# A change to a kernel

A Trainium2 kernel in Tile for eight cores. Each change is traced through the code before it is run; then its result is given, and at the end why.

## The inputs

From the reference program:

~~~python
kernel_name = 'mk_decoder_postln_d1_seqx_r4_1c386c'
~~~

The reference program's inputs, by name, type and shape, before any split over the cores:

~~~text
x: bfloat16 [16, 256, 256]
ctx_1024: bfloat16 [16, 256, 256]
L0_attn_Wq: bfloat16 [256, 256]
L0_attn_bq: bfloat16 [256]
L0_attn_Wk: bfloat16 [256, 256]
L0_attn_bk: bfloat16 [256]
L0_attn_Wv: bfloat16 [256, 256]
L0_attn_bv: bfloat16 [256]
L0_attn_Wo: bfloat16 [256, 256]
L0_attn_bo: bfloat16 [256]
L0_attn_pos_bias: bfloat16 [16, 1023]
L0_xattn_igate_kernel: bfloat16 [768, 4]
L0_xattn_igate_bias: bfloat16 [4]
L0_xattn_fgate_kernel: bfloat16 [768, 4]
L0_xattn_fgate_bias: bfloat16 [4]
L0_xattn_outnorm_scale: bfloat16 [256]
L0_ffn_w_gate: bfloat16 [1024, 256]
L0_ffn_w_up: bfloat16 [1024, 256]
L0_ffn_w_down: bfloat16 [256, 1024]
~~~

## The kernel

This version passes the check below. Lines that stand in the diff are not repeated here, as marked.

~~~python
# ... lines 1 to 16 stand in the diff
    out = outs[0]
    from contextlib import ExitStack
    es = ExitStack()
    with es:
        cst = es.enter_context(tc.sbuf_pool(name="cst", bufs=1))
        wk = es.enter_context(tc.sbuf_pool(name="wk", bufs=2))
        sm = es.enter_context(tc.sbuf_pool(name="sm", bufs=4))
# ... lines 24 to 40 stand in the diff
            wn[n] = w
# ... lines 42 to 63 stand in the diff
            SP.dma_start(out=gk[:, :, k, :], in_=ins[f"L0_xattn_{n}_kernel"][:, :].rearrange("(c p) h -> p c h", p=128))
# ... lines 65 to 131 stand in the diff
        wT = {}
        def w_trans(n, e):
            w = cst.tile([128, 2, 256], BF, name="t" + n)
            transpose4([wn[n][:, ob, ib * 128:(ib + 1) * 128] for ib in range(2) for ob in range(2)], w[:], e)
# ... lines 136 to 155 stand in the diff
                t = b * 2 + q
# ... lines 157 to 172 stand in the diff
                    t = g * 2 + q
                    for ib in range(2):
                        c0 = q * 256 + ib * 128
# ... lines 176 to 288 stand in the diff
            for sb in range(2):
                reg = gp[:, sb * 8:(sb + 1) * 8]
                s0 = c0 + sb * 128
                for c in range(6):
                    src = cT if c < 4 else x1T
                    T.matmul(reg, lhsT=src[:, c % 2, s0:s0 + 128], rhs=gk[:, (c + 2) % 6, :, :].rearrange("p a h -> p (a h)"),
                             start=(c == 0), stop=False)
                T.matmul(reg, lhsT=ones[:, :128], rhs=gbr[:], start=False, stop=True)
# ... lines 297 to 302 stand in the diff
            S.activation(ee[:], af[:], AF.Exp, scale=-1.0)
            ll = sm.tile([128, 2, 4], F32, name="ll", tag="ll")
# ... lines 305 to 316 stand in the diff
            M = sm.tile([4, 256], BF, name="M", tag="M")
# ... lines 318 to 396 stand in the diff
            m1 = sm.tile([128, 1], F32, name="fm1", tag="fm1")
            V.tensor_scalar(m1[:], mx[:], 1e-5, 1.0 / 127.0, op0=OP.max, op1=OP.mult)
            sc = sm.tile([128, 1], F32, name="fsc", tag="fsc")
            V.reciprocal(sc[:], m1[:])
# ... lines 401 to 426 stand in the diff
            V.tensor_scalar(m2[:], mu[:], kp[:], 1e-5, op0=OP.mult, op1=OP.max)
            m3 = sm.tile([128, 1], F32, name="m3", tag="m3")
            V.tensor_scalar(m3[:], m2[:], 1.0 / 127.0, None, op0=OP.mult)
            r3 = sm.tile([128, 1], F32, name="r3", tag="r3")
# ... lines 431 to 470 stand in the diff
~~~

## The check

Each version is built for the chip and then run in the instruction-level simulator with its race detector on. The run must end, and the outputs must be finite and agree with the reference within bounds. A version can fail by a data race, a semaphore race, a deadlock, NaN or inf, wrong values, a read of memory that it has not written, or a refusal by the build. The simulator fills memory that was never written with NaN and refuses most reads of bytes that still belong to an earlier tile. Tile gives a tile its slot at its first write; tiles of one tag take their slots in the order in which the code first writes them, while other ready work may be reordered; a deadlock over slots is found when the kernel is built.

## Change 1, to the kernel above

~~~diff
--- before.py
+++ after.py
@@ -1,16 +1,39 @@
 from concourse import bass, mybir
-from concourse.masks import make_identity
 AF = mybir.ActivationFunctionType
 OP = mybir.AluOpType
 AX = mybir.AxisListType
 BF = mybir.dt.bfloat16
 F16 = mybir.dt.float16
 F32 = mybir.dt.float32
+U16 = mybir.dt.uint16
 CORES = ("core_a", "core_b", "hbm")
 MAGIC = 1536.0
-SHIFT = 40.0
+SHIFT = 50.0
 def input_shard_spec():
     return {"x": (CORES, None, None), "ctx_1024": (CORES, None, None)}
+def chain(*gens):
+    for g in gens:
+        yield from g
+def weave(*lanes):
+    lanes = [list(l) for l in lanes]
+    while lanes:
+        for l in list(lanes):
+            for _ in range(l[1]):
+                try:
+                    next(l[0])
+                except StopIteration:
+                    lanes.remove(l)
+                    break
+def lead(main, *others):
+    others = [list(o) for o in others]
+    for _ in main:
+        for o in list(others):
+            for _ in range(o[1]):
+                try:
+                    next(o[0])
+                except StopIteration:
+                    others.remove(o)
+                    break
 def kernel(tc, ins, outs):
     nc = tc.nc
     V, S, G, T, SP = nc.vector, nc.scalar, nc.gpsimd, nc.tensor, nc.sync
@@ -24,17 +47,18 @@
         ps = es.enter_context(tc.psum_pool(name="ps", bufs=2))
         def big():
             return ps.tile([128, 1024], F32, tag="big", name="big")
-        def acc():
-            return ps.tile([128, 512], F32, tag="acc", name="acc")
+        def acc(dt=F32):
+            return ps.tile([128, 512 if dt == F32 else 1024], dt, tag="acc", name="acc", bufs=3)
         def obank():
-            return ps.tile([128, 512], F32, tag="ob", name="ob")
-        def trt(dt=BF):
-            return ps.tile([128, 1024], dt, tag="acc", name="tr")
-        S.preload_act_table_set("natural_log_exp_and_others")
+            return ps.tile([128, 512], F32, tag="ob", name="ob", bufs=1)
+        yo = cst.tile([128, 4, 256], BF, name="yo")
+        every = [cst.tile([128, 8, 256], BF, name=f"every{t}") for t in range(4)]
+        cc = es.enter_context(tc.collective(replica_groups=[list(range(8))], shared_outs=[e[:] for e in every], sems=4))
+        es.enter_context(tc.manual_schedule(engines={V.engine, S.engine, T.engine, G.engine}))
         xt = cst.tile([128, 4, 256], BF, name="xt")
         SP.dma_start(out=xt[:], in_=ins["x"][:, :, :].rearrange("b (t p) d -> p (b t) d", p=128))
         wn = {}
-        row = {}
+        wrow = {}
         def load_w(n, e):
             w = cst.tile([128, 2, 256], BF, name="n" + n)
             e.dma_start(out=w[:], in_=ins["L0_attn_" + n][:, :].rearrange("(o p) i -> p o i", p=128))
@@ -42,22 +66,35 @@
         def load_row(n, e):
             r = cst.tile([1, 256], BF, name="r" + n)
             e.dma_start(out=r[:], in_=ins["L0_attn_" + n][:].rearrange("(o d) -> o d", o=1))
-            row[n] = r
+            wrow[n] = r
         load_w("Wq", S)
         load_w("Wk", SP)
-        load_row("bq", G)
-        load_row("bk", G)
+        bqk = cst.tile([4, 128], BF, name="bqk")
+        S.dma_start(out=bqk[0:2, :], in_=ins["L0_attn_bq"][:].rearrange("(o d) -> o d", o=2))
+        SP.dma_start(out=bqk[2:4, :], in_=ins["L0_attn_bk"][:].rearrange("(o d) -> o d", o=2))
+        S.preload_act_table_set("natural_log_exp_and_others")
         load_w("Wv", S)
-        load_row("bv", G)
         hank = cst.tile([128, 16, 384], BF, name="hank")
         pb = ins["L0_attn_pos_bias"][:, :]
-        for g in range(4):
+        def load_hank(g):
             src = bass.AP(pb.tensor, pb.offset + g * 4 * 1023, [[1, 128], [1023, 4], [1, 384]])
             SP.dma_start(out=hank[:, g * 4:(g + 1) * 4, :], in_=src)
-        load_w("Wo", SP)
-        load_row("bo", G)
+        load_row("bv", SP)
+        load_hank(0)
+        load_hank(1)
+        load_hank(2)
         cx = cst.tile([128, 4, 256], BF, name="cx")
         SP.dma_start(out=cx[:], in_=ins["ctx_1024"][:, :, :].rearrange("b (t p) d -> p (b t) d", p=128))
+        load_hank(3)
+        fwn = {}
+        def load_ffn(n):
+            shp = [128, 8, 256] if n != "w_down" else [128, 2, 1024]
+            w = cst.tile(shp, BF, name="n" + n)
+            SP.dma_start(out=w[:], in_=ins["L0_ffn_" + n][:, :].rearrange("(o p) i -> p o i", p=128))
+            fwn[n] = w
+        load_ffn("w_gate")
+        load_w("Wo", SP)
+        load_row("bo", SP)
         gk = cst.tile([128, 6, 2, 4], BF, name="gk")
         gbr = cst.tile([1, 8], BF, name="gbr")
         for k, n in enumerate(("igate", "fgate")):
@@ -65,67 +102,65 @@
             SP.dma_start(out=gbr[:, k * 4:(k + 1) * 4], in_=ins[f"L0_xattn_{n}_bias"][:].rearrange("(o h) -> o h", o=1))
         osr = cst.tile([1, 256], BF, name="osr")
         SP.dma_start(out=osr[:], in_=ins["L0_xattn_outnorm_scale"][:].rearrange("(o d) -> o d", o=1))
-        fwn = {}
-        for n in ("w_gate", "w_up"):
-            w = cst.tile([128, 8, 256], BF, name="n" + n)
-            SP.dma_start(out=w[:], in_=ins["L0_ffn_" + n][:, :].rearrange("(o p) i -> p o i", p=128))
-            fwn[n] = w
-        w = cst.tile([128, 2, 1024], BF, name="nw_down")
-        SP.dma_start(out=w[:], in_=ins["L0_ffn_w_down"][:, :].rearrange("(o p) i -> p o i", p=128))
-        fwn["w_down"] = w
-        def band(t, n, op, fill, base, pat, cm, init=0.0):
+        load_ffn("w_up")
+        load_ffn("w_down")
+        def band(t, op, fill, base, pat, cm, init=0.0):
             G.memset(t, init)
             G.affine_select(out=t, in_=t, compare_op=op, fill=fill, base=base, pattern=pat, channel_multiplier=cm)
         ident = cst.tile([128, 128], BF, name="ident")
-        band(ident[:], 128, OP.not_equal, 1.0, 0, [[-1, 128]], 1)
-        ones = cst.tile([1, 512], BF, name="ones")
-        V.memset(ones[:], 1.0)
+        band(ident[:], OP.not_equal, 1.0, 0, [[-1, 128]], 1)
         anti = cst.tile([128, 128], BF, name="anti")
-        band(anti[:], 128, OP.not_equal, 1.0, -127, [[1, 128]], 1)
-        hmask = cst.tile([128, 2, 1], F32, name="hmask")
+        band(anti[:], OP.not_equal, 1.0, -127, [[1, 128]], 1)
+        hmask = cst.tile([128, 2], F32, name="hmask")
         idv = ident[:, :].rearrange("p (a e c) -> p a e c", e=2, c=16)
         for e in range(2):
-            V.tensor_reduce(hmask[:, e, :], idv[:, :, e, :], axis=AX.XY, op=OP.add)
+            V.tensor_reduce(hmask[:, e:e + 1], idv[:, :, e, :], axis=AX.XY, op=OP.add)
         shift = cst.tile([128, 1], F32, name="shift")
         V.memset(shift[:], -SHIFT)
         magic = cst.tile([128, 1], F32, name="magic")
         V.memset(magic[:], MAGIC)
+        mmagic = cst.tile([128, 1], F32, name="mmagic")
+        V.memset(mmagic[:], -MAGIC)
+        ones = cst.tile([1, 128], BF, name="ones")
+        V.memset(ones[:], 1.0)
         Va = cst.tile([128, 4, 16, 17], BF, name="Va")
         V.memset(Va[:], 1.0)
         Ca = cst.tile([128, 4, 4, 65], BF, name="Ca")
-        V.memset(Ca[:], 1.0)
         mhalf = cst.tile([128, 8], F32, name="mhalf")
-        V.memset(mhalf[:], -0.5)
         onesf = cst.tile([128, 128], F32, name="onesf")
-        V.memset(onesf[:], 1.0)
         onesb = cst.tile([128, 1], BF, name="onesb")
-        V.memset(onesb[:], 1.0)
         identh = cst.tile([128, 128], F16, name="identh")
-        G.tensor_copy(identh[:], ident[:])
         identf = cst.tile([128, 128], F32, name="identf")
-        G.tensor_copy(identf[:], ident[:])
         cmask = cst.tile([128, 128], BF, name="cmask")
-        band(cmask[:], 128, OP.is_ge, 1e30, 0, [[1, 128]], -1)
         triu = cst.tile([128, 128], F32, name="triu")
-        band(triu[:], 128, OP.is_ge, 0.0, 0, [[1, 128]], -1, init=1.0)
         selp = cst.tile([4, 4, 128], BF, name="selp")
-        band(selp[:], 128, OP.not_equal, 1.0, 0, [[-1, 4], [0, 128]], 1)
         cen = cst.tile([128, 128], BF, name="cen")
-        V.memset(cen[:], 0.0)
-        for k in range(2):
-            V.memset(cen[k * 64:(k + 1) * 64, k * 64:(k + 1) * 64], -1.0 / 64)
-        V.tensor_tensor(cen[:], cen[:], ident[:], op=OP.add)
+        def late_consts():
+            G.memset(Ca[:], 1.0)
+            G.memset(mhalf[:], -0.5)
+            G.memset(onesf[:], 1.0)
+            G.memset(onesb[:], 1.0)
+            G.tensor_copy(identh[:], ident[:])
+            G.tensor_copy(identf[:], ident[:])
+            band(cmask[:], OP.is_ge, 1e30, 0, [[1, 128]], -1)
+            band(triu[:], OP.is_ge, 0.0, 0, [[1, 128]], -1, init=1.0)
+            band(selp[:], OP.not_equal, 1.0, 0, [[-1, 4], [0, 128]], 1)
+            G.memset(cen[:], 0.0)
+            for k in range(2):
+                G.memset(cen[k * 64:(k + 1) * 64, k * 64:(k + 1) * 64], -1.0 / 64)
+            G.tensor_tensor(cen[:], cen[:], ident[:], op=OP.add)
         def evac(dst, src, eng):
             if eng is S:
                 S.copy(dst, src)
             else:
                 eng.tensor_copy(dst, src)
         def transpose4(src_blocks, dst, eng):
-            t = trt()
+            t = acc(BF)
             n = len(src_blocks)
             for i, sblk in enumerate(src_blocks):
                 T.transpose(t[:, i * 128:(i + 1) * 128], sblk, ident[:])
             evac(dst, t[:, :n * 128].rearrange("p (a b) -> p a b", b=dst.shape[-1]), eng)
+        late_consts()
         xT = cst.tile([128, 2, 512], BF, name="xT")
         for ib in range(2):
             transpose4([xt[:, t, ib * 128:(ib + 1) * 128] for t in range(4)], xT[:, ib:ib + 1, :], V if ib else S)
@@ -136,20 +171,27 @@
             wT[n] = w
         w_trans("Wq", V)
         w_trans("Wk", S)
+        bt = acc(BF)
+        T.transpose(bt[:, 0:4], bqk[:, :], ident[:4, :4])
+        bcol = cst.tile([128, 4], F32, name="bcol")
+        V.tensor_copy(bcol[:], bt[:, 0:4])
+        bq4 = cst.tile([128, 2], F32, name="bq4")
+        V.tensor_scalar(bq4[:], bcol[:, 0:2], 0.25, None, op0=OP.mult)
+        bk1 = cst.tile([128, 2], F32, name="bk1")
+        V.tensor_scalar(bk1[:], bcol[:, 2:4], hmask[:, 1:2], None, op0=OP.mult)
         QT = cst.tile([128, 2, 512], BF, name="QT")
         KT = cst.tile([128, 2, 2, 512], BF, name="KT")
-        def qk_proj(db):
+        def q_proj(db):
             a = acc()
             for ib in range(2):
-                T.matmul(a[:], lhsT=wT["Wq"][:, ib, db * 128:(db + 1) * 128], rhs=xT[:, ib, :], start=(ib == 0), stop=False)
-            T.matmul(a[:], lhsT=row["bq"][:, db * 128:(db + 1) * 128], rhs=ones[:], start=False, stop=True)
-            S.activation(QT[:, db, :], a[:], AF.Copy, scale=0.25)
+                T.matmul(a[:], lhsT=wT["Wq"][:, ib, db * 128:(db + 1) * 128], rhs=xT[:, ib, :], start=(ib == 0), stop=(ib == 1))
+            S.activation(QT[:, db, :], a[:], AF.Identity, scale=0.25, bias=bq4[:, db:db + 1])
+        def k_proj(db):
             a = acc()
             for ib in range(2):
-                T.matmul(a[:], lhsT=wT["Wk"][:, ib, db * 128:(db + 1) * 128], rhs=xT[:, ib, :], start=(ib == 0), stop=False)
-            T.matmul(a[:], lhsT=row["bk"][:, db * 128:(db + 1) * 128], rhs=ones[:], start=False, stop=True)
-            V.tensor_scalar(KT[:, 0, db, :], a[:], hmask[:, 0, :], None, op0=OP.mult)
-            V.tensor_scalar(KT[:, 1, db, :], a[:], hmask[:, 1, :], None, op0=OP.mult)
+                T.matmul(a[:], lhsT=wT["Wk"][:, ib, db * 128:(db + 1) * 128], rhs=xT[:, ib, :], start=(ib == 0), stop=(ib == 1))
+            V.tensor_scalar(KT[:, 0, db, :], a[:], bcol[:, 2 + db:3 + db], hmask[:, 0:1], op0=OP.add, op1=OP.mult)
+            S.activation(KT[:, 1, db, :], a[:], AF.Identity, scale=hmask[:, 1:2], bias=bk1[:, db:db + 1])
         def v_proj(b):
             a = acc()
             for q in range(2):
@@ -157,16 +199,16 @@
                 reg = a[:, q * 256:(q + 1) * 256]
                 for ib in range(2):
                     T.matmul(reg, lhsT=xT[:, ib, t * 128:(t + 1) * 128], rhs=wT["Wv"][:, ib, :], start=(ib == 0), stop=False)
-                T.matmul(reg, lhsT=ones[:, :128], rhs=row["bv"][:], start=False, stop=True)
+                T.matmul(reg, lhsT=ones[:, :128], rhs=wrow["bv"][:], start=False, stop=True)
             V.tensor_copy(Va[:, b * 2:b * 2 + 2, :, 0:16], a[:].rearrange("p (t h d) -> p t h d", d=16, t=2))
-        qk_proj(0)
-        w_trans("Wv", V)
-        v_proj(0)
+        q_proj(0)
+        k_proj(0)
         cT = cst.tile([128, 2, 512], BF, name="cT")
         osb = cst.tile([128, 256], F32, name="osb")
         def ctx_setup():
             for ib in range(2):
                 transpose4([cx[:, t, ib * 128:(ib + 1) * 128] for t in range(4)], cT[:, ib:ib + 1, :], V)
+                yield
             for g in range(2):
                 a = acc()
                 for q in range(2):
@@ -176,113 +218,160 @@
                         T.matmul(a[:, c0:c0 + 128], lhsT=cT[:, ib, t * 128:(t + 1) * 128], rhs=cen[:], start=True, stop=True,
                                  skip_group_check=True)
                 V.tensor_copy(Ca[:, g * 2:g * 2 + 2, :, 0:64], a[:].rearrange("p (t h d) -> p t h d", d=64, t=2))
+                yield
             a = acc()
             T.matmul(a[:, :256], lhsT=ones[:, :128], rhs=osr[:], start=True, stop=True)
             V.tensor_copy(osb[:], a[:, :256])
+            yield
         wqT = {}
         wmean = {}
-        def ffn_weights():
-            for n in ("w_gate", "w_up", "w_down"):
-                wf = fwn[n]
-                flat = wf[:, :, :].rearrange("p a b -> p (a b)")
-                ab = wk.tile([128, 2048], BF, name="ab", tag="ab", bufs=1)
-                V.tensor_scalar(ab[:].bitcast(mybir.dt.uint16), flat.bitcast(mybir.dt.uint16), 0x7FFF, None, op0=OP.bitwise_and)
-                a = acc()
-                for c in range(16):
-                    T.matmul(a[:, 0:1], lhsT=ab[:, c * 128:(c + 1) * 128], rhs=onesb[:, 0:1], start=(c == 0), stop=(c == 15))
-                cs = sm.tile([128, 1], F32, name="wcs")
-                V.tensor_copy(cs[:], a[:, 0:1])
-                T.matmul(a[:, 4:5], lhsT=onesf[:], rhs=cs[:], start=True, stop=True)
-                m = cst.tile([128, 1], F32, name="m" + n)
-                V.tensor_scalar(m[:], a[:, 4:5], 1.0 / 262144.0, 1e-5, op0=OP.mult, op1=OP.max)
-                sc = cst.tile([128, 1], F32, name="s" + n)
-                V.reciprocal(sc[:], m[:])
-                r16 = wk.tile([128, 2048], F16, name="r16", tag="r16", bufs=1)
-                G.tensor_scalar(r16[:], flat, sc[:], MAGIC, op0=OP.mult, op1=OP.add)
-                r17 = wk.tile([128, 2048], F16, name="r17", tag="r17", bufs=1)
-                G.tensor_scalar(r17[:], r16[:], MAGIC + 1, MAGIC - 1, op0=OP.min, op1=OP.max)
-                nb = 2 if n != "w_down" else 8
-                wt = cst.tile([128, nb, 2048 // nb], BF, name="q" + n)
-                wtf = wt[:, :, :].rearrange("p a b -> p (a b)")
-                for g in range(2):
-                    t = trt(F16)
-                    for j in range(8):
-                        if n != "w_down":
-                            c0 = j * 256 + g * 128
-                        else:
-                            ib, ob = divmod(g * 8 + j, 2)
-                            c0 = ob * 1024 + ib * 128
-                        T.transpose(t[:, j * 128:(j + 1) * 128], r17[:, c0:c0 + 128], identh[:])
-                    V.tensor_scalar(wtf[:, g * 1024:(g + 1) * 1024], t[:], -MAGIC, None, op0=OP.add)
-                wqT[n] = wt
-                wmean[n] = m
+        r17s = {}
+        def ffn_scale(n):
+            flat = fwn[n][:, :, :].rearrange("p a b -> p (a b)")
+            ab = wk.tile([128, 2048], BF, name="ab", tag="ab", bufs=1)
+            V.tensor_scalar(ab[:].bitcast(U16), flat.bitcast(U16), 0x7FFF, None, op0=OP.bitwise_and)
+            yield
+            a = acc()
+            for c in range(16):
+                T.matmul(a[:, 0:1], lhsT=ab[:, c * 128:(c + 1) * 128], rhs=onesb[:, 0:1], start=(c == 0), stop=(c == 15))
+            cs = sm.tile([128, 1], F32, name="wcs")
+            V.tensor_copy(cs[:], a[:, 0:1])
+            yield
+            T.matmul(a[:, 4:5], lhsT=onesf[:], rhs=cs[:], start=True, stop=True)
+            m = cst.tile([128, 1], F32, name="m" + n)
+            V.tensor_scalar(m[:], a[:, 4:5], 1.0 / 262144.0, 1e-5, op0=OP.mult, op1=OP.max)
+            sc = cst.tile([128, 1], F32, name="s" + n)
+            V.reciprocal(sc[:], m[:])
+            wmean[n] = m
+            yield
+            r17 = cst.tile([128, 2048], F16, name="q16" + n)
+            for q in range(4):
+                c = slice(q * 512, (q + 1) * 512)
+                r16 = wk.tile([128, 512], F16, name="r16", tag="r16")
+                G.tensor_scalar(r16[:], flat[:, c], sc[:], MAGIC, op0=OP.mult, op1=OP.add)
+                G.tensor_scalar(r17[:, c], r16[:], MAGIC - 1, MAGIC + 1, op0=OP.max, op1=OP.min)
+                yield
+            r17s[n] = r17
+        def ffn_trans(n, e):
+            r17 = r17s[n]
+            nb = 2 if n != "w_down" else 8
+            wt = cst.tile([128, nb, 2048 // nb], BF, name="q" + n)
+            wtf = wt[:, :, :].rearrange("p a b -> p (a b)")
+            for g in range(2):
+                t = acc(F16)
+                for j in range(8):
+                    if n != "w_down":
+                        c0 = j * 256 + g * 128
+                    else:
+                        ib, ob = divmod(g * 8 + j, 2)
+                        c0 = ob * 1024 + ib * 128
+                    T.transpose(t[:, j * 128:(j + 1) * 128], r17[:, c0:c0 + 128], identh[:])
+                dst = wtf[:, g * 1024:(g + 1) * 1024]
+                if e[g] is S:
+                    S.activation(dst, t[:], AF.Identity, bias=mmagic[:])
+                else:
+                    V.tensor_scalar(dst, t[:], -MAGIC, None, op0=OP.add)
+                yield
+            wqT[n] = wt
         def rstd(var, eps, n):
             ve = sm.tile([128, n], F32, name="ve", tag=f"ve{n}")
             V.tensor_scalar(ve[:], var, eps, None, op0=OP.add)
             rs = sm.tile([128, n], F32, name="rs", tag=f"rs{n}")
             G.tensor_tensor(rs[:], ve[:], mhalf[:, :n], op=OP.pow)
             return rs
-        def layernorm(dst, src):
+        def layernorm(dst, src, e):
             st = sm.tile([128, 6], F32, name="st", tag="st")
             V.bn_stats(st[:], src)
             mv = sm.tile([128, 2], F32, name="mv", tag="mv")
             V.bn_aggr(mv[:], st[:])
             rs = rstd(mv[:, 1:2], 1e-5, 1)
-            V.tensor_scalar(dst, src, mv[:, 0:1], rs[:], op0=OP.subtract, op1=OP.mult)
+            yield
+            if e is S:
+                nb = sm.tile([128, 1], F32, name="nb", tag="nb")
+                V.scalar_tensor_tensor(nb[:], mv[:, 0:1], -1.0, rs[:], op0=OP.mult, op1=OP.mult)
+                S.activation(dst, src, AF.Identity, scale=rs[:], bias=nb[:])
+            else:
+                V.tensor_scalar(dst, src, mv[:, 0:1], rs[:], op0=OP.subtract, op1=OP.mult)
         x1 = cst.tile([128, 4, 256], BF, name="x1")
         x1T = cst.tile([128, 2, 512], BF, name="x1T")
         x2 = cst.tile([128, 4, 256], F32, name="x2")
-        yo = cst.tile([128, 4, 256], BF, name="yo")
-        def attn_core(b, hooks={}):
-            Op = [obank(), obank()]
-            for hp in range(8):
+        lall = cst.tile([128, 4, 16], F32, name="lall")
+        oTs = {}
+        PAIRS = [(hb + a, hb + a + 2) for hb in (0, 8) for a in (0, 1, 4, 5)]
+        def attn(b):
+            Os = {}
+            pend = []
+            def scores(i):
                 s = big()
-                for k in range(2):
-                    h = hp * 2 + k
-                    reg = s[:, k * 512:(k + 1) * 512]
+                for k, h in enumerate(PAIRS[i]):
                     for kb in range(2):
                         c0 = 128 - 128 * kb
-                        T.matmul(reg[:, kb * 256:(kb + 1) * 256], lhsT=anti[:], rhs=hank[:, h, c0:c0 + 256],
+                        T.matmul(s[:, k * 512 + kb * 256:k * 512 + kb * 256 + 256], lhsT=anti[:], rhs=hank[:, h, c0:c0 + 256],
                                  start=(kb == 0), stop=False, skip_group_check=True)
-                for k in range(2):
-                    h = hp * 2 + k
-                    reg = s[:, k * 512:(k + 1) * 512]
-                    db, st, e = h // 8, (h % 8) // 2, h % 2
-                    for kb in range(2):
+                for kb in range(2):
+                    for k, h in enumerate(PAIRS[i]):
+                        db, st, e = h // 8, (h % 8) // 2, h % 2
                         k0 = b * 256 + kb * 128
-                        T.matmul(reg[:, kb * 256:(kb + 1) * 256], lhsT=KT[st * 32:(st + 1) * 32, e, db, k0:k0 + 128],
+                        T.matmul(s[:, k * 512 + kb * 256:k * 512 + kb * 256 + 256],
+                                 lhsT=KT[st * 32:(st + 1) * 32, e, db, k0:k0 + 128],
                                  rhs=QT[st * 32:(st + 1) * 32, db, b * 256:(b + 1) * 256],
                                  start=False, stop=(kb == 1), skip_group_check=True)
                 P = wk.tile([128, 1024], BF, name="P", tag="P", bufs=4)
                 S.activation(P[:], s[:], AF.Exp, bias=shift[:])
-                for k in range(2):
-                    h = hp * 2 + k
+                pend.append((i, P))
+            def pv():
+                i, P = pend.pop(0)
+                half = i // 4
+                if i % 4 == 0:
+                    Os[half] = obank()
+                for k, h in enumerate(PAIRS[i]):
                     for qt in range(2):
+                        o0 = (qt * 8 + h % 8) * 17
                         for kb in range(2):
-                            T.matmul(Op[qt][:, h * 17:(h + 1) * 17],
-                                     lhsT=P[:, k * 512 + kb * 256 + qt * 128:k * 512 + kb * 256 + qt * 128 + 128],
-                                     rhs=Va[:, b * 2 + kb, h, :], start=(kb == 0), stop=(kb == 1), skip_group_check=True)
-                if hp in hooks:
-                    hooks[hp]()
-            return Op
-        def attn_post(b, Op):
+                            p0 = k * 512 + kb * 256 + qt * 128
+                            T.matmul(Os[half][:, o0:o0 + 17], lhsT=P[:, p0:p0 + 128], rhs=Va[:, b * 2 + kb, h, :],
+                                     start=(kb == 0), stop=(kb == 1), skip_group_check=True)
+                if i % 4 == 3:
+                    ov = Os[half][:, :272].rearrange("p (h d) -> p h d", d=17)
+                    V.tensor_copy(lall[:, b * 2 + half, :], ov[:, :, 16])
+                    rc = sm.tile([128, 16, 1], F32, name="rc", tag="rc")
+                    V.reciprocal(rc[:], ov[:, :, 16:17])
+                    on = wk.tile([128, 2, 128], BF, name="on", tag="on", bufs=4)
+                    V.tensor_tensor(on[:].rearrange("p q (h d) -> p (q h) d", d=16), ov[:, :, 0:16],
+                                    rc[:].to_broadcast([128, 16, 16]), op=OP.mult)
+                    ons[b, half] = on
+            scores(0)
+            yield
+            for i in range(1, 8):
+                scores(i)
+                yield
+                pv()
+                yield
+            pv()
+            yield
+        ons = {}
+        def post(b, e):
+            oT = wk.tile([128, 2, 256], BF, name="oT", tag="oT")
+            for half in range(2):
+                transpose4([ons[b, half][:, qt, :] for qt in range(2)], oT[:, half:half + 1, :], V)
+                yield
+            aa = {}
             for qt in range(2):
                 t = b * 2 + qt
-                ov = Op[qt][:, :272].rearrange("p (h d) -> p h d", d=17)
-                rc = sm.tile([128, 16, 1], F32, name="rc", tag="rc")
-                V.reciprocal(rc[:], ov[:, :, 16:17])
-                on = wk.tile([128, 256], BF, name="on", tag="on")
-                V.tensor_tensor(on[:].rearrange("p (h d) -> p h d", d=16), ov[:, :, 0:16],
-                                rc[:].to_broadcast([128, 16, 16]), op=OP.mult)
-                oT = wk.tile([128, 2, 128], BF, name="oT", tag="oT")
-                transpose4([on[:, 0:128], on[:, 128:256]], oT[:], V)
                 a = acc()
                 for ib in range(2):
-                    T.matmul(a[:, :256], lhsT=oT[:, ib, :], rhs=wT["Wo"][:, ib, :], start=(ib == 0), stop=False)
+                    T.matmul(a[:, :256], lhsT=oT[:, ib, qt * 128:(qt + 1) * 128], rhs=wT["Wo"][:, ib, :], start=(ib == 0), stop=False)
                 T.matmul(a[:, :256], lhsT=ident[:], rhs=xt[:, t, :], start=False, stop=False)
-                T.matmul(a[:, :256], lhsT=ones[:, :128], rhs=row["bo"][:], start=False, stop=True)
-                layernorm(x1[:, t, :], a[:, :256])
+                T.matmul(a[:, :256], lhsT=ones[:, :128], rhs=wrow["bo"][:], start=False, stop=True)
+                aa[qt] = layernorm(x1[:, t, :], a[:, :256], e)
+                next(aa[qt])
+                yield
+            for qt in range(2):
+                t = b * 2 + qt
+                for _ in aa[qt]:
+                    pass
                 transpose4([x1[:, t, ib * 128:(ib + 1) * 128] for ib in range(2)], x1T[:, :, t * 128:(t + 1) * 128], V)
+                yield
         def xattn(b):
             c0 = b * 256
             gp = acc()
@@ -297,6 +386,7 @@
             g = sm.tile([128, 2, 2, 4], F32, name="g", tag="g")
             V.tensor_copy(g[:].rearrange("p a b c -> p (a b c)"), gp[:, :16])
             fg = g[:, :, 1, :]
+            yield
             af = sm.tile([128, 2, 4], F32, name="af", tag="af")
             S.activation(af[:], fg, AF.Abs)
             ee = sm.tile([128, 2, 4], F32, name="ee", tag="ee")
@@ -305,12 +395,17 @@
             S.activation(ll[:], ee[:], AF.Ln, bias=1.0)
             lf = sm.tile([128, 2, 4], F32, name="lf", tag="lf")
             V.scalar_tensor_tensor(lf[:], fg, 0.0, ll[:], op0=OP.min, op1=OP.subtract)
+            yield
+            gp = acc()
             T.matmul(gp[:, 16:20], lhsT=triu[:], rhs=lf[:, 0, :], start=True, stop=True, skip_group_check=True)
             T.matmul(gp[:, 20:24], lhsT=onesf[:], rhs=lf[:, 0, :], start=True, stop=False, skip_group_check=True)
             T.matmul(gp[:, 20:24], lhsT=triu[:], rhs=lf[:, 1, :], start=False, stop=True, skip_group_check=True)
             csp = gp[:, 16:24].rearrange("p (a h) -> p a h", h=4)
             col = sm.tile([128, 2, 4], F32, name="col", tag="col")
             V.scalar_tensor_tensor(col[:], csp, -1.0, g[:, :, 0, :], op0=OP.mult, op1=OP.add)
+            cs = sm.tile([128, 2, 4], F32, name="cs", tag="cs")
+            V.tensor_copy(cs[:], csp)
+            yield
             ar = acc()
             for sb in range(2):
                 T.transpose(ar[0:4, sb * 128:(sb + 1) * 128], col[:, sb, :], identf[:])
@@ -318,79 +413,93 @@
             neg = sm.tile([4, 256], F32, name="neg", tag="neg")
             V.tensor_copy(neg[:], ar[0:4, 0:256])
             V.tensor_tensor_scan(M[:], neg[:], neg[:], -3.0e38, op0=OP.max, op1=OP.bypass)
-            mt = trt()
+            yield
+            mt = acc(BF)
             for sb in range(2):
                 T.transpose(mt[:, sb * 4:sb * 4 + 4], M[:, sb * 128:(sb + 1) * 128], ident[:4, :4])
-            ms = sm.tile([128, 2, 4], F32, name="ms", tag="ms")
-            V.tensor_copy(ms[:], mt[:, 0:8].rearrange("p (a h) -> p a h", h=4))
             nn = sm.tile([128, 2, 4], F32, name="nn", tag="nn")
-            V.tensor_tensor(nn[:], csp, ms[:], op=OP.add)
+            V.tensor_tensor(nn[:], cs[:], mt[:, 0:8].rearrange("p (a h) -> p a h", h=4), op=OP.add)
             en = sm.tile([128, 2, 4], F32, name="en", tag="en")
             S.activation(en[:], nn[:], AF.Exp, scale=-1.0)
-            C = []
-            for tb in range(2):
+            yield
+            D = [wk.tile([128, 4, 256 - tb * 128], F32, name="D", tag=f"D{tb}") for tb in range(2)]
+            C = [wk.tile([128, 4, 256 - tb * 128], BF, name="Ct", tag=f"Ct{tb}") for tb in range(2)]
+            def dbank(tb, heads):
                 s0 = tb * 128
                 ns = 256 - s0
-                if tb == 0:
-                    db_, qb_ = big(), big()
-                    d, qk = db_[:], qb_[:]
-                else:
-                    db_ = big()
-                    d, qk = db_[:, 0:512], None
-                    qa_, qb_ = db_, None
-                dv = d.rearrange("p (h s) -> p h s", s=ns)
-                for h in range(4):
-                    T.matmul(dv[:, h, :], lhsT=selp[0:4, h, :], rhs=M[:, s0:256],
-                             start=(h % 2 == 0 if tb == 0 else h == 0), stop=False, skip_group_check=True)
-                for h in range(4):
-                    T.matmul(dv[:, h, 0:128], lhsT=ident[:], rhs=cmask[:], start=False, stop=True, skip_group_check=True)
-                D = wk.tile([128, 4, ns], F32, name="D", tag=f"D{tb}")
-                for h in range(4):
-                    S.activation(D[:, h, :], dv[:, h, :], AF.Exp, bias=col[:, tb, h:h + 1], scale=-1.0)
-                Ct = wk.tile([128, 4, ns], BF, name="Ct", tag=f"Ct{tb}")
-                for e in range(2):
-                    if tb == 0:
-                        qv = qk[:, e * 512:(e + 1) * 512].rearrange("p (h s) -> p h s", s=ns)
-                    else:
-                        qv = (db_[:, 512:1024] if e == 0 else obank()[:, 0:512])[:, 0:256].rearrange("p (h s) -> p h s", s=ns)
-                    for hh in range(2):
-                        h = hh * 2 + e
-                        T.matmul(qv[:, hh, :], lhsT=cT[e * 64:e * 64 + 64, hh, c0 + s0:c0 + s0 + 128],
-                                 rhs=x1T[e * 64:e * 64 + 64, hh, c0 + s0:c0 + 256], start=(hh == 0), stop=True, skip_group_check=True)
-                    V.scalar_tensor_tensor(Ct[:, e::2, :], qv, 0.125, D[:, e::2, :], op0=OP.mult, op1=OP.mult)
-                C.append(Ct)
+                dv = acc()[:, 0:len(heads) * ns].rearrange("p (h s) -> p h s", s=ns)
+                for i, h in enumerate(heads):
+                    T.matmul(dv[:, i, :], lhsT=selp[0:4, h, :], rhs=M[:, s0:256], start=(i == 0), stop=False, skip_group_check=True)
+                for i, h in enumerate(heads):
+                    T.matmul(dv[:, i, 0:128], lhsT=ident[:], rhs=cmask[:], start=False, stop=True, skip_group_check=True)
+                for i, h in enumerate(heads):
+                    S.activation(D[tb][:, h, :], dv[:, i, :], AF.Exp, bias=col[:, tb, h:h + 1], scale=-1.0)
+            def qkbank(tb, e):
+                s0 = tb * 128
+                ns = 256 - s0
+                qv = acc()[:, 0:2 * ns].rearrange("p (h s) -> p h s", s=ns)
+                for hh in range(2):
+                    T.matmul(qv[:, hh, :], lhsT=cT[e * 64:e * 64 + 64, hh, c0 + s0:c0 + s0 + 128],
+                             rhs=x1T[e * 64:e * 64 + 64, hh, c0 + s0:c0 + 256], start=(hh == 0), stop=True, skip_group_check=True)
+                V.scalar_tensor_tensor(C[tb][:, e::2, :], qv, 0.125, D[tb][:, e::2, :], op0=OP.mult, op1=OP.mult)
+            dbank(0, (0, 2))
+            yield
+            dbank(0, (1, 3))
+            yield
+            qkbank(0, 0)
+            yield
+            dbank(1, (0, 1, 2, 3))
+            yield
+            qkbank(0, 1)
+            yield
+            qkbank(1, 0)
+            qkbank(1, 1)
+            yield
+            hvs = []
             for sb in range(2):
-                t = b * 2 + sb
-                hp = obank()
+                hp = acc()
                 for h in range(4):
                     for tb in range(sb + 1):
                         T.matmul(hp[:, h * 65:(h + 1) * 65], lhsT=C[tb][:, h, (sb - tb) * 128:(sb - tb) * 128 + 128],
                                  rhs=Ca[:, b * 2 + tb, h, :], start=(tb == 0), stop=(tb == sb), skip_group_check=True)
-                hv = hp[:, :260].rearrange("p (h d) -> p h d", d=65)
-                n1 = sm.tile([128, 4, 1], F32, name="n1", tag="n1")
-                V.tensor_tensor(n1[:], hv[:, :, 64:65], en[:, sb, :].unsqueeze(2), op=OP.max)
-                ng = sm.tile([128, 4, 1], F32, name="ng", tag="ng")
-                V.scalar_tensor_tensor(ng[:], hv[:, :, 64:65], -1.0, n1[:], op0=OP.mult, op1=OP.max)
-                n2 = sm.tile([128, 4, 1], F32, name="n2", tag="n2")
-                V.tensor_scalar(n2[:], ng[:], 1e-6, 0.0031622776601683794, op0=OP.add, op1=OP.mult)
-                n3 = sm.tile([128, 4, 1], F32, name="n3", tag="n3")
-                V.tensor_tensor(n3[:], n2[:], n2[:], op=OP.mult)
-                sq = wk.tile([128, 4, 64], F32, name="sq", tag="sq")
-                S.activation(sq[:], hv[:, :, 0:64], AF.Square, scale=0.125)
-                vr = sm.tile([128, 4, 1], F32, name="vr", tag="vr")
-                V.tensor_reduce(vr[:], sq[:], axis=AX.X, op=OP.add)
-                ve = sm.tile([128, 4], F32, name="ve4", tag="ve4")
-                V.tensor_tensor(ve[:], vr[:, :, 0], n3[:, :, 0], op=OP.add)
-                rs = sm.tile([128, 4], F32, name="rs4", tag="rs4")
-                G.tensor_tensor(rs[:], ve[:], mhalf[:, :4], op=OP.pow)
-                hs = wk.tile([128, 256], F32, name="hs", tag="hs")
-                V.tensor_tensor(hs[:].rearrange("p (h d) -> p h d", d=64), hv[:, :, 0:64],
-                                rs[:].unsqueeze(2).to_broadcast([128, 4, 64]), op=OP.mult)
-                hs2 = wk.tile([128, 256], F32, name="hs2", tag="hs2")
-                G.tensor_tensor(hs2[:], hs[:], osb[:], op=OP.mult)
-                r2 = wk.tile([128, 256], F32, name="r2", tag="r2")
-                V.tensor_tensor(r2[:], hs2[:], x1[:, t, :], op=OP.add)
-                layernorm(x2[:, t, :], r2[:])
+                hvs.append(hp[:, :260].rearrange("p (h d) -> p h d", d=65))
+            lanes = [xtail(b, sb, hvs[sb], en) for sb in range(2)]
+            while lanes:
+                for l in list(lanes):
+                    try:
+                        next(l)
+                        yield
+                    except StopIteration:
+                        lanes.remove(l)
+        def xtail(b, sb, hv, en):
+            t = b * 2 + sb
+            sq = wk.tile([128, 4, 64], F32, name="sq", tag="sq")
+            S.activation(sq[:], hv[:, :, 0:64], AF.Square, scale=0.125)
+            n1 = sm.tile([128, 4, 1], F32, name="n1", tag="n1")
+            V.tensor_tensor(n1[:], hv[:, :, 64:65], en[:, sb, :].unsqueeze(2), op=OP.max)
+            ng = sm.tile([128, 4, 1], F32, name="ng", tag="ng")
+            V.scalar_tensor_tensor(ng[:], hv[:, :, 64:65], -1.0, n1[:], op0=OP.mult, op1=OP.max)
+            n2 = sm.tile([128, 4, 1], F32, name="n2", tag="n2")
+            V.tensor_scalar(n2[:], ng[:], 1e-6, 0.0031622776601683794, op0=OP.add, op1=OP.mult)
+            n3 = sm.tile([128, 4, 1], F32, name="n3", tag="n3")
+            V.tensor_tensor(n3[:], n2[:], n2[:], op=OP.mult)
+            yield
+            vr = sm.tile([128, 4, 1], F32, name="vr", tag="vr")
+            V.tensor_reduce(vr[:], sq[:], axis=AX.X, op=OP.add)
+            ve = sm.tile([128, 4], F32, name="ve4", tag="ve4")
+            V.tensor_tensor(ve[:], vr[:, :, 0], n3[:, :, 0], op=OP.add)
+            rs = sm.tile([128, 4], F32, name="rs4", tag="rs4")
+            G.tensor_tensor(rs[:], ve[:], mhalf[:, :4], op=OP.pow)
+            yield
+            hs = wk.tile([128, 256], F32, name="hs", tag="hs")
+            V.tensor_tensor(hs[:].rearrange("p (h d) -> p h d", d=64), hv[:, :, 0:64],
+                            rs[:].unsqueeze(2).to_broadcast([128, 4, 64]), op=OP.mult)
+            hs2 = wk.tile([128, 256], F32, name="hs2", tag="hs2")
+            G.tensor_tensor(hs2[:], hs[:], osb[:], op=OP.mult)
+            r2 = wk.tile([128, 256], F32, name="r2", tag="r2")
+            G.tensor_tensor(r2[:], hs2[:], x1[:, t, :], op=OP.add)
+            yield
+            yield from layernorm(x2[:, t, :], r2[:], S)
         def ffn(t):
             mx = sm.tile([128, 1], F32, name="fmx", tag="fmx")
             V.tensor_reduce(mx[:], x2[:, t, :], axis=AX.X, op=OP.max, apply_absolute_value=True)
@@ -401,26 +510,32 @@
             xq = wk.tile([128, 256], F16, name="xq", tag="xq")
             V.tensor_scalar(xq[:], x2[:, t, :], sc[:], MAGIC, op0=OP.mult, op1=OP.add)
             zs = sm.tile([128, 1], F32, name="zs", tag="zs")
-            G.tensor_scalar(zs[:], m1[:], wmean["w_gate"][:], 0.5, op0=OP.mult, op1=OP.mult)
+            V.tensor_scalar(zs[:], m1[:], wmean["w_gate"][:], None, op0=OP.mult)
             kp = sm.tile([128, 1], F32, name="kp", tag="kp")
-            G.tensor_scalar(kp[:], zs[:], m1[:], wmean["w_up"][:], op0=OP.mult, op1=OP.mult)
-            tt = trt(F16)
+            V.tensor_scalar(kp[:], m1[:], wmean["w_up"][:], None, op0=OP.mult)
+            yield
+            tt = acc(F16)
             for ib in range(2):
                 T.transpose(tt[:, ib * 128:(ib + 1) * 128], xq[:, ib * 128:(ib + 1) * 128], identh[:])
             xqT = wk.tile([128, 2, 128], BF, name="xqT", tag="xqT")
             V.tensor_scalar(xqT[:].rearrange("p a b -> p (a b)"), tt[:, :256], MAGIC + 127, -MAGIC, op0=OP.min, op1=OP.add)
+            yield
             u = wk.tile([128, 1024], F32, name="u", tag="u")
+            gus = []
             for c in range(2):
                 gu = big()
                 for k, n in enumerate(("w_gate", "w_up")):
                     for ib in range(2):
                         T.matmul(gu[:, k * 512:(k + 1) * 512], lhsT=xqT[:, ib, :], rhs=wqT[n][:, ib, c * 512:(c + 1) * 512],
                                  start=(ib == 0), stop=(ib == 1))
-                th = wk.tile([128, 512], F32, name="th", tag="th")
-                S.activation(th[:], gu[:, 0:512], AF.Tanh, scale=zs[:])
-                v1 = wk.tile([128, 512], F32, name="v1", tag="v1")
-                V.scalar_tensor_tensor(v1[:], th[:], 1.0, gu[:, 0:512], op0=OP.add, op1=OP.mult)
-                V.tensor_tensor(u[:, c * 512:(c + 1) * 512], v1[:], gu[:, 512:1024], op=OP.mult)
+                th = wk.tile([128, 512], F32, name="th", tag="th", bufs=4)
+                S.activation(th[:], gu[:, 0:512], AF.Silu, scale=zs[:])
+                gus.append((gu, th))
+                yield
+            for c in range(2):
+                gu, th = gus[c]
+                V.tensor_tensor(u[:, c * 512:(c + 1) * 512], th[:], gu[:, 512:1024], op=OP.mult)
+            yield
             mu = sm.tile([128, 1], F32, name="mu", tag="mu")
             V.tensor_reduce(mu[:], u[:], axis=AX.X, op=OP.max, apply_absolute_value=True)
             m2 = sm.tile([128, 1], F32, name="m2", tag="m2")
@@ -431,40 +546,41 @@
             V.reciprocal(r3[:], m3[:])
             s2 = sm.tile([128, 1], F32, name="s2", tag="s2")
             V.tensor_tensor(s2[:], r3[:], kp[:], op=OP.mult)
+            sd = sm.tile([128, 1], F32, name="sd", tag="sd")
+            V.tensor_tensor(sd[:], m3[:], wmean["w_down"][:], op=OP.mult)
             hq = wk.tile([128, 1024], F16, name="hq", tag="hq")
-            S.activation(hq[:], u[:], AF.Identity, bias=magic[:], scale=s2[:])
-            tt = trt(F16)
-            for k in range(8):
-                T.transpose(tt[:, k * 128:(k + 1) * 128], hq[:, k * 128:(k + 1) * 128], identh[:])
+            for c in range(2):
+                S.activation(hq[:, c * 512:(c + 1) * 512], u[:, c * 512:(c + 1) * 512], AF.Identity, bias=magic[:], scale=s2[:])
+            yield
             hT = wk.tile([128, 1024], BF, name="hT", tag="hT")
-            V.tensor_scalar(hT[:], tt[:], MAGIC + 127, -MAGIC, op0=OP.min, op1=OP.add)
-            a = obank()
+            for c in range(2):
+                tt = acc(F16)
+                for k in range(4):
+                    kk = c * 4 + k
+                    T.transpose(tt[:, k * 128:(k + 1) * 128], hq[:, kk * 128:(kk + 1) * 128], identh[:])
+                V.tensor_scalar(hT[:, c * 512:(c + 1) * 512], tt[:, :512], MAGIC + 127, -MAGIC, op0=OP.min, op1=OP.add)
+            yield
+            a = acc()
             for k in range(8):
                 T.matmul(a[:, :256], lhsT=hT[:, k * 128:(k + 1) * 128], rhs=wqT["w_down"][:, k, :], start=(k == 0), stop=(k == 7))
-            sd = sm.tile([128, 1], F32, name="sd", tag="sd")
-            G.tensor_tensor(sd[:], m3[:], wmean["w_down"][:], op=OP.mult)
             r = wk.tile([128, 256], F32, name="r", tag="r")
             V.scalar_tensor_tensor(r[:], a[:, :256], sd[:], x2[:, t, :], op0=OP.mult, op1=OP.add)
-            layernorm(yo[:, t, :], r[:])
-        every = [cst.tile([128, 8, 256], BF, name=f"every{t}") for t in range(4)]
+            yield
+            yield from layernorm(yo[:, t, :], r[:], V)
+            yield
+            send(t)
         ov = out[:, :, :].rearrange("(r b) (q p) d -> p r b q d", r=8, p=128)
-        with tc.collective(replica_groups=[list(range(8))], shared_outs=[e[:] for e in every], sems=4) as cc:
-            def send(t):
-                n = cc.remote_dma_broadcast_einops(every[t][:], yo[:, t, :], remote_sem=cc.sems[t], repeat="R p f -> S p R f")
-                cc.wait_inc(cc.sems[t], n, acquire=[every[t][:]])
-                SP.dma_start(out=ov[:, :, t // 2, t % 2, :], in_=every[t][:])
-            def late():
-                qk_proj(1)
-                w_trans("Wo", V)
-                v_proj(1)
-            Op = attn_core(0, {0: late})
-            attn_post(0, Op)
-            ctx_setup()
-            xattn(0)
-            Op = attn_core(1)
-            attn_post(1, Op)
-            ffn_weights()
-            xattn(1)
-            for t in range(4):
-                ffn(t)
-                send(t)
+        def send(t):
+            n = cc.remote_dma_broadcast_einops(every[t][:], yo[:, t, :], remote_sem=cc.sems[t], repeat="R p f -> S p R f")
+            cc.wait_inc(cc.sems[t], n, acquire=[every[t][:]])
+            SP.dma_start(out=ov[:, :, t // 2, t % 2, :], in_=every[t][:])
+        def fn(f, *a):
+            f(*a)
+            yield
+        fill = chain(fn(w_trans, "Wv", V), fn(v_proj, 0), fn(q_proj, 1), fn(k_proj, 1), fn(v_proj, 1), ctx_setup(),
+                     fn(w_trans, "Wo", V), ffn_scale("w_gate"), ffn_scale("w_up"), ffn_scale("w_down"))
+        lead(attn(0), (fill, 1))
+        tr = chain(ffn_trans("w_gate", (S, V)), ffn_trans("w_up", (S, V)), ffn_trans("w_down", (S, V)))
+        weave((attn(1), 1), (chain(post(0, V), xattn(0)), 1), (chain(fill, tr), 1))
+        weave((chain(post(1, V), xattn(1)), 2), (chain(fn(lambda: None), fn(lambda: None), ffn(0)), 1), (chain(fn(lambda: None), fn(lambda: None), ffn(1)), 1))
+        weave((ffn(2), 1), (ffn(3), 1))
~~~

### Trace

1. Hunks in order.
 - Header: `U16`, `SHIFT = 50.0`, and the helpers `chain`, `weave`, `lead`.
 - Pools: `acc` bufs=3, `ob` bufs=1, `trt` folded into `acc(dt)`, `big` unchanged. `cc` opens early, and `manual_schedule` covers V, S, T and G.
 - Loads: `bqk`, `load_hank(g)` and `load_ffn` are reordered.
 - Constants: many move to G in `late_consts`; `mmagic` is new; `ones` shrinks to 128.
 - Projections: biases go through `bcol`, `bq4`, `bk1`, and `qk_proj` is split.
 - FFN weights become `ffn_scale` and `ffn_trans` generators.
 - `layernorm`, `attn`, `post`, `xattn`, `xtail` and `ffn` become generators. `ffn` uses Silu and keeps two `big` tiles in `gus`.
 - Tail: one `lead` and three `weave` calls order everything.

2. PSUM space. `big` is [128,1024] F32, 4 KiB or two banks, with the pool's bufs=2: four banks. `acc` is 2 KiB times 3 and `ob` 2 KiB times 1. The total is 8 banks, which the Trainium skill (PSUM page) gives as all there are per partition. It fits, and no third `big` slot exists.

3. Bias path. `bqk[0:2]` holds bq and `bqk[2:4]` holds bk. `T.transpose(bt[:, 0:4], bqk[:, :], ident[:4, :4])` gives columns 0,1 for bq and 2,3 for bk. QT = 0.25·a + 0.25·bq. KT[0] = (a+bk)·hmask0, and KT[1] = a·hmask1 + bk·hmask1. These equal the old values. `ones` at 128 columns suffices, because the 512-wide bias matmuls are gone.

4. Do names exist before their reads? `late_consts()` runs before the first `transpose4`, so `Ca`, `onesf`, `onesb`, `identh` and `cen` are written ahead of `lead`. `ons` is assigned after `def attn`, but before the generator body runs. `send` is likewise defined before any `next`. These close.

5. `lead(attn(0), (fill, 1))`. Step 1 is `scores(0)`, then Wv; step 2 `scores(1)`, then `v_proj(0)`; step 3 `pv()`, which reads `Va` just written. `q_proj(1)` and `k_proj(1)` are fill steps 3 and 4, while `scores(4)` (heads 8 up) is step 8. `PAIRS` gives (0,2),(1,3),(4,6),(5,7), then the same plus 8: each head once. The `ob` tile is read out at i=3, before `pv` at i=4 asks for the one slot. Order holds. Sixteen fill steps run; 11 finish through Wo and 5 are in `ffn_scale("w_gate")`.

6. Fill has 2+7+7+6 = 22 steps left. `post(0)` holds a0 from round 3 and a1 from round 4. `ffn_scale("w_up")` holds one from round 4 to 5. That is three live. Round 5 begins with the last read of a0 before `transpose4` takes an `acc`, so one is free. Later the two `hp` tiles live from round 18 to about 23, while `ffn_trans` uses one transient tile per step. Three again, which suffices.

7. Operands. `nn` reads `cs` (SBUF) and `mt` (PSUM); `u` reads `th` (SBUF) and `gu` (PSUM); `on` reads `ov` (PSUM) and `rc` (SBUF). No VectorE instruction has two PSUM tensor inputs. G touches only SBUF. Silu with `scale=zs` (no 0.5) is z·sigmoid(z) of the scaled gate. `kp` drops the `zs` factor, which Silu now carries. Values agree.

8. Second weave, steps per lane. Lane 0, `chain(post(1, V), xattn(1))`, takes 2 steps a round. `post` yields six times: steps 1-6. In `xattn`: 7 gates, 8 `af` to `lf`, 9 `cs`, 10 `M`, 11 `nn`/`en`, 12 `dbank(0, (0, 2))`, 13 `dbank(0, (1, 3))`, 14 `qkbank(0, 0)`, 15 `dbank(1, ...)`, 16 `qkbank(0, 1)`, 17 both `qkbank(1, e)`, 18 `hvs`. Lanes 1 and 2 spend rounds 1 and 2 on the empty `fn`. Then in `ffn`: round 3 `xq`, round 4 `xqT`, round 5 `gu` for c=0, round 6 `gu` for c=1, round 7 the two `u` products.

9. `acc` in that weave: a0,a1 are live only from round 2 to round 3, and the `hp` pair from round 9 beside one transient tile at a time. Closed.

10. `big` in that weave. Round 5: ffn(0) takes slot A, ffn(1) takes slot B. Round 6: ffn(0) runs `gu = big()` for c=1 and writes it on T. Are A or B free? A's accessors are the matmuls, the Silu, and `V.tensor_tensor(u[:, c * 512:(c + 1) * 512], th[:], gu[:, 512:1024], op=OP.mult)`, which stands after the loop, in round 7. So T must wait at round 6 for a V instruction of round 7. That alone is not a cycle: V might reach it without T.

11. Can V reach it? V's order in round 7 starts with lane 0, steps 13 and 14. Step 14 is `qkbank(0, 0)`: T writes `qv`, then `V.scalar_tensor_tensor(C[tb][:, e::2, :], qv, 0.125, ...)`. Only after that does lane 1 give V its `u` product on A. The T instructions for `qv` come in round 7, after the round 6 matmuls for the c=1 `gu` of ffn(0) and ffn(1). The cycle: T at `gu` c=1 waits for A; A waits for V's `u`; V's `u` stands behind V's `C` product; that product waits for T's `qv`; that stands behind `gu` c=1 on T.

12. Does anything break it? `manual_schedule` lists T and V, and nothing printed lets either overtake in trace order; VectorE is also a FIFO queue on the chip, per the Trainium skill on ScalarE, VectorE and GpSimdE queues. Slot B is no help: its `u` belongs to ffn(1) in the same round 7, still later. `qkbank` takes its bank from `acc`, so its slot is not the obstacle; its position on T is. Bigs of `attn(1)` were all read by Exp before this weave, so exactly two are available.

13. The last weave, `weave((ffn(2), 1), (ffn(3), 1))`, has the same third request, but between it and the `u` product of ffn(2) no V instruction needs T. That one would drain.

14. Weighing. Values, operands, writers before readers and `acc` counts hold where checked. The one fault is the third `big` request in round 6 of the second weave against two slots, with V held behind a T instruction queued after the request. It holds on every schedule that keeps the written order of T and V. The forecast is a deadlock over slots, found at build; the remaining doubt is whether the manual schedule keeps that order strictly.

Verdict before the run: it deadlocks (chance of passing: 14 in 100).

### Result

The version deadlocked.

~~~text
concourse.bass_interp.DeadlockException: Deadlock detected!
Tile big_1206 (needed by I-1207, InstMatmult from kernel.py::529) is waiting for a slot of tag 'big' (without tag= or offset=, a tile's tag is its name) of pool 'ps' (bufs=2); all of that tag's slots are held by big_1173, big_1181.
If the tiles on a line above must be live at the same time, raise bufs= for their tag or give some of them another tag.
Core 0, ins I-1208, InstMatmult from kernel.py::529 deadlocked waiting for instruction I-1207, InstMatmult from kernel.py::529 to start in instruction I-1208
Core 0, ins I-1209, InstMatmult from kernel.py::529 deadlocked waiting for instruction I-1208, InstMatmult from kernel.py::529 to start in instruction I-1209
Core 0, ins I-1212, InstActivation from kernel.py::532 deadlocked waiting for instruction I-1208, InstMatmult from kernel.py::529 to complete in instruction I-1212
Core 0, ins I-1212, InstActivation from kernel.py::532 deadlocked waiting for instruction I-1210, InstMatmult from kernel.py::529 to complete in instruction I-1212
Core 0, ins I-1215, InstMatmult from kernel.py::529 deadlocked waiting for instruction I-1207, InstMatmult from /opt
~~~

## Trying a fix

Steps 10 and 11 found this: `big_1206` is ffn(0)'s `gu` for c=1, `big_1173` and `big_1181` the c=0 tiles. The message is cut at `/opt`. A repair must put each `u` product before the next `big()` of its lane; PSUM has no bank for a third slot.

~~~diff
--- before.py
+++ after.py
@@ -522,5 +522,4 @@
             yield
             u = wk.tile([128, 1024], F32, name="u", tag="u")
-            gus = []
             for c in range(2):
                 gu = big()
@@ -531,9 +530,6 @@
                 th = wk.tile([128, 512], F32, name="th", tag="th", bufs=4)
                 S.activation(th[:], gu[:, 0:512], AF.Silu, scale=zs[:])
-                gus.append((gu, th))
-                yield
-            for c in range(2):
-                gu, th = gus[c]
                 V.tensor_tensor(u[:, c * 512:(c + 1) * 512], th[:], gu[:, 512:1024], op=OP.mult)
+                yield
             yield
             mu = sm.tile([128, 1], F32, name="mu", tag="mu")
~~~

Each `gu` is now fully read within the step that takes it, so every `big()` waits only for V and S instructions written earlier, in both ffn weaves. The yields keep their number, and the `acc` order is unchanged: at most two older tiles stay live at a request. `u` keeps two buffers for two lanes. No space is added. The risk is a fault in values or races that the deadlock hid, in the Silu, the sends or the bias path. Chance of passing: 77 in 100.

The patched version passed the check.

The patched version passed the check, which bears out the slot order as the fault and shows that the deadlock hid no second fault that the check finds; it was not run on a chip. The patch removes the wait for a product written after the request. It gives up the change's placing of both `u` products after the second `big` request, and keeps the yields and the weaves; the step that held the two products is now empty. The sentence before the patch that a repair must put each `u` product before the next `big()` of its lane is too strict. It is enough that the product that frees the slot neither needs, nor stands on V behind an instruction that needs, T work queued after the request. By step 13, the last weave meets that with its products after the request.

## Why change 1 failed

The deciding rule is in the code: `big` has two slots under the pool's `bufs=2`, `manual_schedule` names T and V, and a slot is free only after its tile's last reader. Before the change each `u` product stood in the loop pass that took its `gu`, and the tiles of one `ffn` call were used up before the next call began, so no request for `big` stood ahead of the reader that had to free its slot. With the change, the product that reads ffn(0)'s first `gu` stands after the third request. On V it is also behind the product of `qkbank(0, 0)`, whose matmuls stand on T behind that request, and this closes the cycle.

On a chip. The build stops while the instructions are being ordered, so no program exists and nothing reaches a chip.

The trace in hindsight. Steps 10 and 11 decided it, and they hold: the third request in round 6, the releasing product in round 7, and `qkbank(0, 0)` ahead of it on V. Recounted and agreeing: 8 PSUM banks, 16 yields of `attn`, 22 fill steps left, and lane 0's steps 13 and 14 in round 7. Step 12 rested on a guess, that the manual schedule keeps T and V in written order; the deadlock supports it, though the V link is not printed. Step 13's claim that the last weave drains was not tested, because the patched version frees each `gu` before the next request there too. Step 14 named no second fault, and the pass of the patched version showed none.

To carry over. When a kernel's generators are interleaved under a manual schedule, count the live tiles of each PSUM tag at every round, and check that the last reader of the tile to be freed neither needs, nor stands on its engine behind an instruction that needs, directly or through other engines, work queued after the waiting request.
